# A change to a kernel

A Trainium2 kernel in Tile for eight cores. Each change is traced through the code before it is run; then its result is given, and at the end why.

## The inputs

From the reference program:

~~~python
kernel_name = 'mk_adaln_d1_jaxref_r4_b24731'
~~~

The reference program's inputs, by name, type and shape, before any split over the cores:

~~~text
L0_attn_x: bfloat16 [1, 4096, 256]
L0_attn_Wq: bfloat16 [256, 256]
L0_attn_Wk: bfloat16 [256, 256]
L0_attn_Wv: bfloat16 [256, 256]
L0_attn_Wg: bfloat16 [256, 256]
L0_attn_Wgk1: bfloat16 [256, 16]
L0_attn_Wgk2: bfloat16 [16, 256]
L0_attn_bgk2: bfloat16 [256]
L0_attn_gamma: bfloat16 [256]
L0_attn_beta: bfloat16 [256]
L0_attn_Wout: bfloat16 [256, 256]
L0_ffn_W1: bfloat16 [8, 256, 1024]
L0_ffn_b1: bfloat16 [8, 1024]
L0_ffn_W2: bfloat16 [8, 1024, 256]
L0_ffn_b2: bfloat16 [8, 256]
L0_ffn_Wr: bfloat16 [256, 8]
L0_ffn_br: bfloat16 [8]
L0_c: bfloat16 [1, 256]
L0_wmod: bfloat16 [256, 1536]
~~~

## The kernel

This version passes the check below. Parts that the changes do not touch are left out, as marked.

~~~python
import numpy as np
import ml_dtypes
from contextlib import ExitStack
import concourse.bass as bass
import concourse.tile as tile
from concourse import mybir
F32 = mybir.dt.float32
BF = mybir.dt.bfloat16
ACT = mybir.ActivationFunctionType
ALU = mybir.AluOpType
NPBF = ml_dtypes.bfloat16
GROUPS = [list(range(8))]
NOSYNC = mybir.DependencyInfo(mybir.DependencyClass.NoSync, mybir.DependencyReason.DATA)
SYNC = mybir.DependencyInfo(mybir.DependencyClass.Sync, mybir.DependencyReason.DATA)
CAP = 192
# ... lines 16 to 18 left out
def _consts():
    i = np.arange(128)
    ident = np.eye(128)
    causal = (i[:, None] <= i[None, :]).astype(np.float32)
    tri_mid = (causal - 0.5) * (-1.0 / 16)
    strict = (i[:, None] < i[None, :]).astype(np.float32)
    same = (i[:, None] // 16 == i[None, :] // 16).astype(np.float32)
    blk = (i[:, None] // 16 == np.arange(8)[None, :]).astype(np.float32)
    par = ((i[:, None] // 16) % 2 == np.arange(2)[None, :]).astype(np.float32)
# ... lines 28 to 36 left out
    coef = np.broadcast_to((coef * (-1.0 / 16)).reshape(1, 48), (128, 48))
    iota = np.broadcast_to(np.arange(1, CAP + 1)[None, :], (128, CAP))
    up = (np.arange(4)[:, None] // 2 + np.arange(8)[None, :]) % 2 == 0
    sgn = np.broadcast_to(np.where(up, 1.0, -1.0).reshape(1, 32), (128, 32))
    off = np.broadcast_to(np.where(up, 1.0, float(CAP)).reshape(1, 32), (128, 32))
    a = np.concatenate([ident, tri_mid, same, blk, par, vmask, coef], axis=1)
    b = np.concatenate([causal, strict, np.ones((128, 128)), iota, sgn, off], axis=1)
# ... lines 44 to 48 left out
def kernel(tc: tile.TileContext, ins: dict, outs: list) -> None:
# ... lines 50 to 52 left out
    T = x_d.shape[1]
    NT = T // 128
    V, S, G, P, Y = nc.vector, nc.scalar, nc.gpsimd, nc.tensor, nc.sync
# ... lines 56 to 63 left out
    def preload(name):
        p = S.preload_act_table_set(name)
# ... lines 66 to 70 left out
    def act(*a, **k):
        i = S.activation(*a, **k)
        tc.add_manual_dep(i.ins, state["pre"].ins.name, NOSYNC, reason="table order")
        state["since"].append(i)
        return i
    with ExitStack() as es:
        sb = es.enter_context(tc.sbuf_pool(name="sb", bufs=1))
        wk = es.enter_context(tc.sbuf_pool(name="wk", bufs=2))
        ps = es.enter_context(tc.psum_pool(name="ps", bufs=1))
        def pt(shape, dt, name, tag, bufs):
            return ps.tile(shape, dt, name=name, tag=tag, bufs=bufs)
        tr = lambda shape, dt, name: pt(shape, dt, name, "tr", 2)
        mm = lambda shape, dt, name: pt(shape, dt, name, "mm", 2)
        sct = lambda shape, dt, name: pt(shape, dt, name, "sc", 2)
        acct = lambda shape, dt, name: pt(shape, dt, name, "acc", 2)
# ... lines 86 to 92 left out
        S.dma_start(out=c_sb[:], in_=ins["L0_c"][0].rearrange("(k p) -> p k", p=128))
        S.dma_start(out=csta[:], in_=csta_d[:, :])
# ... lines 95 to 99 left out
        S.dma_start(out=wgk1[:], in_=kview("L0_attn_Wgk1"))
        wgk2 = sb.tile([17, 256], BF, name="wgk2")
        G.dma_start(out=wgk2[0:16, :], in_=ins["L0_attn_Wgk2"][:, :])
        G.dma_start(out=wgk2[16:17, :], in_=ins["L0_attn_bgk2"][:].unsqueeze(0))
        wq = sb.tile([128, 2, 256], BF, name="wq")
        wkv = sb.tile([128, 2, 512], BF, name="wkv")
        wg = sb.tile([128, 2, 256], BF, name="wg")
        wo = sb.tile([128, 2, 256], BF, name="wo")
        Y.dma_start(out=wkv[:, :, 0:256], in_=kview("L0_attn_Wk"))
        Y.dma_start(out=wkv[:, :, 256:512], in_=kview("L0_attn_Wv"))
        Y.dma_start(out=wq[:], in_=kview("L0_attn_Wq"))
        rank_sb = sb.tile([128, 2], F32, name="rank_sb")
        Y.dma_start(out=rank_sb[:], in_=rank_d[bass.ds(pid_y, 1), :].broadcast_to([128, 2]))
# ... lines 113 to 116 left out
        Y.dma_start(out=wo[:], in_=kview("L0_attn_Wout"))
# ... lines 118 to 121 left out
        wr = sb.tile([128, 2, 8], BF, name="wr")
        Y.dma_start(out=wr[:], in_=kview("L0_ffn_Wr"))
# ... lines 124 to 127 left out
        w1 = [sb.tile([128, 2, 1024], BF, name=f"w1_{e}") for e in range(8)]
        w2 = [sb.tile([128, 8, 256], BF, name=f"w2_{e}") for e in range(8)]
        def load_expert(e):
            a = Y.dma_start(out=w1[e][:], in_=ins["L0_ffn_W1"][e].rearrange("(k p) n -> p k n", p=128))
            b = Y.dma_start(out=w2[e][:], in_=ins["L0_ffn_W2"][e].rearrange("(b p) n -> p b n", p=128))
# ... lines 133 to 141 left out
        ident = cut(csta, 128)
        tri_mid = cut(csta, 128)
        same = cut(csta, 128)
# ... lines 145 to 150 left out
        strict = cut(cstb, 128)
        onesm = cut(cstb, 128)
        iota = cut(cstb, CAP)
        sgn = cut(cstb, 32)
        off = cut(cstb, 32)
        ENG = mybir.EngineType
        es.enter_context(manual := ExitStack())
        manual.enter_context(tc.manual_schedule(engines={ENG.PE, ENG.DVE, ENG.Activation, ENG.Pool}))
# ... lines 159 to 164 left out
        z1T = sb.tile([17, T], BF, name="z1T")
        G.memset(z1T[:], 1.0)
        R = sb.tile([128, 2, 13, 16], BF, name="R")
        G.memset(R[:], 0.0)
        st_in = sb.tile([128, 264], F32, name="st_in")
        G.memset(st_in[:], 0.0)
        lt = sb.tile([128, NT, 32], F32, name="lt")
        G.memset(lt[:], 0.0)
        onesf = sb.tile([128, 128], F32, name="onesf")
        G.memset(onesf[:], 1.0)
        Pms = [sb.tile([128, NT, 2, CAP], BF, name=f"Pm{i}") for i in range(2)]
        Pws = [sb.tile([128, NT, 2, CAP], BF, name=f"Pw{i}") for i in range(2)]
        for t in Pms + Pws:
            G.memset(t[:], 0.0)
        wps = acct([128, 512], F32, "wps")
        def spin(n, w=512):
            for i in range(n):
                P.matmul(wps[:, 0:w], warm[:, 0:128], warm[:, 0:w], start=True, stop=True)
        spin(9)
        def stats(xin, mv):
            st = wk.tile([128, 6], F32, name="st", bufs=4)
            V.bn_stats(st[:], xin)
            V.bn_aggr(mv, st[:])
        def rstd(var, rs):
            act(rs, var, ACT.Ln, bias=eps[:])
            act(rs, rs, ACT.Exp, scale=-0.5)
        mv1 = sb.tile([128, NT, 2], F32, name="mv1")
        rs1 = sb.tile([128, NT], F32, name="rs1")
        sc = sb.tile([128, 2], F32, name="sc")
        act(sc[:], c_sb[:], ACT.Exp, scale=-1.0)
        st1 = sb.tile([128, NT, 6], F32, name="st1")
        V.bn_stats(st1[:, 0, :], x_sb[:, 0, :])
        V.bn_stats(st1[:, 1, :], x_sb[:, 1, :])
        V.bn_stats(st1[:, 2, :], x_sb[:, 2, :])
        V.tensor_scalar(sc[:], sc[:], 1.0, None, ALU.add)
        V.bn_stats(st1[:, 3, :], x_sb[:, 3, :])
        V.reciprocal(sc[:], sc[:])
        for j in range(NT):
            V.bn_aggr(mv1[:, j, :], st1[:, j, :])
        scb = sb.tile([128, 2], BF, name="scb")
        V.tensor_tensor(scb[:], sc[:], c_sb[:], ALU.mult)
        rstd(mv1[:, :, 1], rs1[:])
        preload("softplus")
        xn = sb.tile([128, NT, 256], BF, name="xn")
        def ln_apply(j):
            V.tensor_scalar(xn[:, j, :], x_sb[:, j, :], mv1[:, j, 0:1], rs1[:, j : j + 1], ALU.subtract, ALU.mult)
        def mod_mm(offs):
            mp = tr([128, 2 * len(offs)], F32, "mp")
            for vi, o_ in enumerate(offs):
                for b in range(2):
                    for k in range(2):
                        P.matmul(mp[:, vi * 2 + b : vi * 2 + b + 1], wmod[:, k, o_ + b * 128 : o_ + b * 128 + 128],
                                 scb[:, k : k + 1], start=(k == 0), stop=(k == 1))
            return mp
        def tpose(g):
            tp = tr([128, 2, 2, 128], BF, "tp")
            for i in range(2):
                for k in range(2):
                    P.transpose(tp[:, k, i, :], xn[:, 2 * g + i, k * 128 : k * 128 + 128], ident)
            return tp
        mp = mod_mm((0, 256))
        hT = sb.tile([128, 2, T], BF, name="hT")
        m1 = sb.tile([128, 4], F32, name="m1")
        def h_evac(g, k, tp):
            ts = slice(g * 256, g * 256 + 256)
            if k == 0:
                V.tensor_scalar(hT[:, 0, ts], tp[:, 0].rearrange("p i t -> p (i t)"), m1[:, 2:3], m1[:, 0:1], ALU.mult, ALU.add)
            else:
                S.activation(hT[:, 1, ts], tp[:, 1].rearrange("p i t -> p (i t)"), ACT.Identity, scale=m1[:, 3:4], bias=m1[:, 1:2])
        z1p = mm([16, T], F32, "z1p")
        def z1(g):
            ts = slice(g * 256, g * 256 + 256)
            for k in (0, 1):
                P.matmul(z1p[:, ts], wgk1[:, k, :], hT[:, k, ts], start=(k == 0), stop=(k == 1))
            V.tensor_copy(z1T[0:16, ts], z1p[:, ts])
        def z2(g):
            zp = sct([128, 2, 256], F32, "zp")
            for i in range(2):
                P.matmul(zp[:, i, :], z1T[:, (g * 2 + i) * 128 : (g * 2 + i + 1) * 128], wgk2[:], start=True, stop=True)
            return zp
        def kv_proj(g, w0, tag):
            kp = tag([128, 2, 256], F32, "kp")
            for i in range(2):
                j = g * 2 + i
# ... lines 249 to 285 stand in the diff
            gp = sct([128, 2, 256], F32, "gp")
# ... lines 287 to 362 stand in the diff
        V.tensor_copy(pay[:, 0:32].rearrange("p (b v) -> p b v", b=2), pre[:, :, :, NT - 1])
        every = sb.tile([128, 8, 64], F32, name="every")
        with tc.collective(replica_groups=GROUPS, shared_outs=[every[:]], sems=1) as cc:
            (recv,) = cc.sems
            inc = cc.remote_dma_broadcast_einops(every[:], pay[:], remote_sem=recv, repeat="R p f -> S p R f")
            cc.wait_inc(recv, inc, acquire=[every[:]])
        lt_i = V.tensor_tensor(lt[:, 1:NT, :].rearrange("p c (b v) -> p b v c", b=2), pre[:, :, :, 0 : NT - 1],
                               Ds[:, :, 9:12, :].rearrange("p b c v -> p b v c"), ALU.mult)
# ... lines 371 to 389 stand in the diff
            r0 = qd * 32
            sps = sct([128, 2, 2, 128], F32, "sps")
            for b in range(2):
                P.matmul(sps[:, b].rearrange("p a t -> p (a t)"), kT[r0 : r0 + 32, b, j * 128 : j * 128 + 128],
                         qE[r0 : r0 + 32, b, j, :, :].rearrange("p a t -> p (a t)"), start=True, stop=True)
            sv = sps[:].rearrange("p b a t -> p (b a) t")
            if qd % 2 == 1:
                raw = wk.tile([128, 4, 128], BF, name="raw", bufs=3)
                S.copy(raw[:], sv)
                G.affine_select(A[:, j, qd], raw[:], [[0, 4], [1, 128]], ALU.is_ge, 0.0, base=0, channel_multiplier=-1)
            else:
                V.tensor_tensor(A[:, j, qd], sv, causal.unsqueeze(1).broadcast_to([128, 4, 128]), ALU.mult)
        def av(j):
            for qd in range(4):
                for b in range(2):
                    for a in range(2):
# ... lines 406 to 456 stand in the diff
        def expand(j, eng):
# ... lines 458 to 478 stand in the diff
        x2 = sb.tile([128, NT, 256], F32, name="x2")
        xn2 = sb.tile([128, NT, 256], BF, name="xn2")
        scs = sb.tile([128, NT, 8], F32, name="scs")
        mx = sb.tile([128, NT, 8], F32, name="mx")
        M = sb.tile([128, NT, 8], BF, name="M")
        Msg = sb.tile([128, NT, 8], BF, name="Msg")
        mv2 = sb.tile([128, NT, 2, 2], F32, name="mv2")
        rs2 = sb.tile([128, NT, 2], F32, name="rs2")
        nm2 = sb.tile([128, NT], F32, name="nm2")
        C = [dict() for _ in range(NT)]
        def s_state(j):
            if j == 1:
                score(2, 2)
                score(2, 3)
                expand(2, V)
                expand(3, G)
            if j == 2:
                av(2)
                for qd in range(4):
                    score(3, qd)
            if j == 3:
                av(3)
            for b in range(2):
                for a in range(2):
                    P.matmul(ops[j // 2][:, j % 2, b * 128 : b * 128 + 128], qE[:, b, j, a, :],
                             Sm[:, j, b].rearrange("p h v -> p (h v)"), start=False, stop=(j % 2 == 1 and b == 1 and a == 1),
                             skip_group_check=True)
        def s_o(j):
            o = wk.tile([128, 256], F32, name="o")
            V.scalar_tensor_tensor(o[:], Ep[:, j, :], 1e30, ops[j // 2][:, j % 2, :], ALU.min, ALU.mult)
            C[j]["o"] = o
            stats(o[:], mv2[:, j, 0, :])
            rstd(mv2[:, j, 0, 1:2], rs2[:, j, 0:1])
        def s_on(j):
            on = wk.tile([128, 256], BF, name="on")
            V.tensor_scalar(on[:], C[j]["o"][:], mv2[:, j, 0, 0:1], rs2[:, j, 0:1], ALU.subtract, ALU.mult)
            op2 = tr([128, 2, 128], BF, "op2")
            for k in range(2):
                P.transpose(op2[:, k, :], on[:, k * 128 : k * 128 + 128], ident)
            C[j]["op2"] = op2
        def s_y(j):
# ... lines 520 to 528 stand in the diff
        def s_st2(j):
            stats(C[j]["pr"][:], mv2[:, j, 1, :])
            rstd(mv2[:, j, 1, 1:2], rs2[:, j, 1:2])
        def s_xn2(j):
            V.tensor_scalar(nm2[:, j : j + 1], mv2[:, j, 1, 0:1], rs2[:, j, 1:2], -1.0, ALU.mult, ALU.mult)
            S.activation(xn2[:, j, :], C[j]["pr"][:], ACT.Identity, scale=rs2[:, j, 1:2], bias=nm2[:, j : j + 1])
            S.copy(x2[:, j, :], C[j]["pr"][:])
            hp2 = tr([128, 2, 128], BF, "hp2")
            for k in range(2):
                P.transpose(hp2[:, k, :], xn2[:, j, k * 128 : k * 128 + 128], ident)
            C[j]["hp2"] = hp2
        def s_rt(j):
            x2T = wk.tile([128, 2, 128], BF, name="x2T")
            S.copy(x2T[:], C[j]["hp2"][:])
            scp = tr([128, 8], F32, "scp")
            for i in range(2):
                for k in range(2):
                    P.matmul(scp[:], x2T[:, k, :], wr2[:, i, k, :], start=(i == 0 and k == 0), stop=False)
            for i in range(2):
# ... lines 548 to 557 stand in the diff
            brp = tr([1, 8], F32, "brp")
            for k in range(2):
                for i in range(2):
                    P.matmul(brp[:], sbc[:, i, k : k + 1], wr[:, k, :], start=(k == 0 and i == 0), stop=False)
            P.matmul(brp[:], ones[:, 0:1], br[:], start=False, stop=True)
            V.tensor_copy(brf[:, 0, :], brp[:])
            V.tensor_tensor(brf[:, 1, :], brp[:], brf[:, 0, :], ALU.subtract)
        brf = sb.tile([1, 2, 8], BF, name="brf")
        stages = [s_state, s_o, s_on, s_y, s_st2, s_xn2, s_rt, s_m]
        for step in range(len(stages) + NT - 1):
            if step == 5:
                router_bias()
            for j in range(NT):
# ... lines 571 to 593 stand in the diff
        def build(pr_, a):
# ... lines 595 to 638 stand in the diff
        wT = sb.tile([8, NT, 128], BF, name="wT")
# ... lines 640 to 684 stand in the diff
        with tc.collective(replica_groups=GROUPS, shared_outs=[allf[:]], sems=1) as cc:
            (recv,) = cc.sems
            inc = cc.remote_dma_broadcast_einops(allf[:], fin[:].rearrange("p j d -> p (j d)"), remote_sem=recv,
                                                 repeat="R p f -> S p R f")
            cc.wait_inc(recv, inc, acquire=[allf[:]])
        ov = out[0].rearrange("(r j p) d -> p (r j) d", p=128, j=NT)
        Y.dma_start(out=ov, in_=allf[:].rearrange("p r (j d) -> p (r j) d", d=256))
~~~

## The check

Each version is built for the chip and then run in the instruction-level simulator with its race detector on. The run must end, and the outputs must be finite and agree with the reference within bounds. A version can fail by a data race, a semaphore race, a deadlock, NaN or inf, wrong values, a read of memory that it has not written, or a refusal by the build. The simulator fills memory that was never written with NaN and refuses most reads of bytes that still belong to an earlier tile. Tile gives a tile its slot at its first write; tiles of one tag take their slots in the order in which the code first writes them, while other ready work may be reordered; a deadlock over slots is found when the kernel is built.

## Change 1, to the kernel above

~~~diff
--- before.py
+++ after.py
@@ -249,37 +249,34 @@
                 for k in range(2):
                     P.matmul(kp[:, i, :], hT[:, k, j * 128 : j * 128 + 128], wkv[:, k, w0 : w0 + 256], start=(k == 0), stop=(k == 1))
             return kp
-        ln_apply(0)
-        ln_apply(1)
+        tps = []
+        for j in range(NT):
+            ln_apply(j)
+            if j % 2 == 1:
+                tps.append(tpose(j // 2))
         V.tensor_copy(m1[:, 0:2], mp[:, 0:2])
         V.tensor_scalar(m1[:, 2:4], mp[:, 2:4], 1.0, None, ALU.add)
-        tp0 = tpose(0)
-        ln_apply(2)
-        h_evac(0, 0, tp0)
-        h_evac(0, 1, tp0)
-        ln_apply(3)
+        for g in range(2):
+            h_evac(g, 0, tps[g])
+            h_evac(g, 1, tps[g])
+        sp = sb.tile([128, NT, 256], BF, name="sp")
         z1(0)
-        tp1 = tpose(1)
-        h_evac(1, 0, tp1)
-        h_evac(1, 1, tp1)
-        spin(2, 256)
-        zp0 = z2(0)
         z1(1)
         spin(1, 256)
-        sp = sb.tile([128, NT, 256], BF, name="sp")
+        zp0 = z2(0)
         act(sp[:, 0:2, :], zp0[:], ACT.Softplus, scale=-1.0)
-        kp0 = kv_proj(0, 0, mm)
         zp1 = z2(1)
         act(sp[:, 2:4, :], zp1[:], ACT.Softplus, scale=-1.0)
         preload("natural_log_exp_and_others")
+        kp0 = kv_proj(0, 0, mm)
         k_sb = sb.tile([128, NT, 256], BF, name="k_sb")
-        V.tensor_copy(k_sb[:, 0:2, :], kp0[:])
         par = sb.tile([128, 2], F32, name="par")
         V.tensor_copy(par[:], par_b)
         blkf = sb.tile([128, 8], F32, name="blkf")
         V.tensor_copy(blkf[:], blk)
         vmf = sb.tile([128, 16], F32, name="vmf")
         V.tensor_copy(vmf[:], vmask)
+        V.tensor_copy(k_sb[:, 0:2, :], kp0[:])
         Ep = sb.tile([128, NT, 256], F32, name="Ep")
         vb = sb.tile([128, NT, 256], BF, name="vb")
         def cum(g):
@@ -287,76 +284,63 @@
             for i in range(2):
                 P.matmul(gp[:, i, :], tri_mid, sp[:, g * 2 + i, :], start=True, stop=True)
             return gp
-        vp0 = kv_proj(0, 256, acct)
+        gp0 = cum(0)
         kp1 = kv_proj(1, 0, mm)
-        gp0 = cum(0)
+        V.tensor_copy(k_sb[:, 2:4, :], kp1[:])
         gp1 = cum(1)
-        V.tensor_copy(k_sb[:, 2:4, :], kp1[:])
         tcol = tr([128, 2, 12], F32, "tcol")
         for b in range(2):
             for j in range(NT):
                 P.matmul(tcol[:, b, :], sp[:, j, b * 128 : b * 128 + 128], coef[:, j * 12 : j * 12 + 12],
                          start=(j == 0), stop=(j == NT - 1))
+        vp0 = kv_proj(0, 256, acct)
+        vp1 = kv_proj(1, 256, acct)
         ecol = sb.tile([128, 2, 12], F32, name="ecol")
-        vp1 = kv_proj(1, 256, acct)
-        mp = mod_mm((768, 1024, 512, 1280))
         act(ecol[:], tcol[:], ACT.Exp)
         Em0 = wk.tile([128, 2, 256], F32, name="Em")
         act(Em0[:], gp0[:], ACT.Exp, scale=-1.0)
         Em1 = wk.tile([128, 2, 256], F32, name="Em")
         act(Em1[:], gp1[:], ACT.Exp, scale=-1.0)
-        m2 = sb.tile([128, 8], F32, name="m2")
-        V.tensor_copy(m2[:, 0:2], mp[:, 0:2])
-        V.tensor_scalar(m2[:, 2:4], mp[:, 2:4], 1.0, None, ALU.add)
-        V.tensor_copy(m2[:, 4:8], mp[:, 4:8])
-        g1 = sb.tile([128, 4], F32, name="g1")
-        V.tensor_scalar(g1[:], m2[:, 4:8], 0.0, 2.0, ALU.is_ge, ALU.mult)
-        gq = sb.tile([128, 4], F32, name="gq")
-        V.scalar_tensor_tensor(gq[:], m2[:, 4:8], -1.0, m2[:, 4:8], ALU.mult, ALU.max)
-        V.scalar_tensor_tensor(vb[:, 0:2, :], Em0[:], 1e30, vp0[:], ALU.min, ALU.mult)
         G.tensor_tensor(R[:, :, 1:13, :], ecol[:].unsqueeze(3).broadcast_to([128, 2, 12, 16]),
                         vmf[:].unsqueeze(1).unsqueeze(1).broadcast_to([128, 2, 12, 16]), ALU.mult)
+        V.scalar_tensor_tensor(vb[:, 0:2, :], Em0[:], 1e30, vp0[:], ALU.min, ALU.mult)
         V.scalar_tensor_tensor(vb[:, 2:4, :], Em1[:], 1e30, vp1[:], ALU.min, ALU.mult)
         kT = sb.tile([128, 2, T], BF, name="kT")
+        qT = sb.tile([128, 2, T], BF, name="qT")
         qE = sb.tile([128, 2, NT, 2, 128], BF, name="qE")
-        def kT_proj(b):
+        def kq_proj(w_ap, dst):
             kp2 = mm([128, T], F32, "kp2")
             for k in range(2):
-                P.matmul(kp2[:], wkv[:, k, b * 128 : b * 128 + 128], hT[:, k, :], start=(k == 0), stop=(k == 1))
-            S.copy(kT[:, b, :], kp2[:])
-        def q_proj(b):
-            qp = mm([128, T], F32, "qp")
-            for k in range(2):
-                P.matmul(qp[:], wq[:, k, b * 128 : b * 128 + 128], hT[:, k, :], start=(k == 0), stop=(k == 1))
-            return qp[:].rearrange("p (j t) -> p j t", t=128)
-        kT_proj(0)
-        qv0 = q_proj(0)
+                P.matmul(kp2[:], w_ap(k), hT[:, k, :], start=(k == 0), stop=(k == 1))
+            S.copy(dst, kp2[:])
+        kq_proj(lambda k: wkv[:, k, 0:128], kT[:, 0, :])
+        Dc = sct([128, 2, 13, 16], F32, "Dc")
         kvp = tr([128, NT, 2, 2, 16], F32, "kvp")
         for j in range(NT):
+            if j == 2:
+                P.matmul(Dc[:].rearrange("p b c v -> p (b c v)"), same, R[:].rearrange("p b c v -> p (b c v)"), start=True, stop=True)
             for b in range(2):
                 for qd in range(4):
                     c0 = b * 128 + qd * 32
                     P.matmul(kvp[qd * 32 : qd * 32 + 32, j, b].rearrange("p a v -> p (a v)"), k_sb[:, j, c0 : c0 + 32],
                              vb[:, j, c0 : c0 + 32], start=True, stop=True)
+        Ds = sb.tile([128, 2, 13, 16], F32, name="Ds")
+        S.copy(Ds[:], Dc[:])
         act(Ep[:, 0:2, :], gp0[:], ACT.Exp)
         act(Ep[:, 2:4, :], gp1[:], ACT.Exp)
-        Dc = sct([128, 2, 13, 16], F32, "Dc")
-        P.matmul(Dc[:].rearrange("p b c v -> p (b c v)"), same, R[:].rearrange("p b c v -> p (b c v)"), start=True, stop=True)
-        Ds = sb.tile([128, 2, 13, 16], F32, name="Ds")
-        S.copy(Ds[:], Dc[:])
-        S.activation(qE[:, 0, :, 1, :], qv0, ACT.Copy, scale=par[:, 1:2])
-        kT_proj(1)
+        kq_proj(lambda k: wkv[:, k, 128:256], kT[:, 1, :])
+        kq_proj(lambda k: wq[:, k, 0:128], qT[:, 0, :])
+        kq_proj(lambda k: wq[:, k, 128:256], qT[:, 1, :])
         pay = sb.tile([128, 64], F32, name="pay")
         kve = sb.tile([128, NT, 2, 16], F32, name="kve")
         V.tensor_scalar(kve[:], kvp[:, :, :, 0, :], par[:, 0:1], None, ALU.mult)
-        V.tensor_scalar(gq[:], gq[:], 0.25, None, ALU.max)
+        d0 = sb.tile([128, 2, 16, NT], F32, name="d0")
+        V.tensor_copy(d0[:], Ds[:, :, 0:4, :].rearrange("p b c v -> p b v c"))
         kvx = sb.tile([128, NT, 2, 16], F32, name="kvx")
         V.scalar_tensor_tensor(kvx[:], kvp[:, :, :, 1, :], par[:, 1:2], kve[:], ALU.mult, ALU.add)
-        d0 = sb.tile([128, 2, 16, NT], F32, name="d0")
-        V.tensor_copy(d0[:], Ds[:, :, 0:4, :].rearrange("p b c v -> p b v c"))
+        V.tensor_scalar(pay[:, 32:64].rearrange("p (b v) -> p b v", b=2), Ds[:, :, 12, :], rank_sb[:, 0:1], None, ALU.mult)
         d1 = sb.tile([128, 2, 16, NT], F32, name="d1")
         V.tensor_tensor(d1[:], kvx[:].rearrange("p j b v -> p b v j"), Ds[:, :, 8:12, :].rearrange("p b c v -> p b v c"), ALU.mult)
-        V.tensor_scalar(pay[:, 32:64].rearrange("p (b v) -> p b v", b=2), Ds[:, :, 12, :], rank_sb[:, 0:1], None, ALU.mult)
         pre = sb.tile([128, 2, 16, NT], F32, name="pre")
         V.tensor_tensor_scan(pre[:].rearrange("p b v c -> p (b v c)"), d0[:].rearrange("p b v c -> p (b v c)"),
                              d1[:].rearrange("p b v c -> p (b v c)"), 0.0, ALU.mult, ALU.add)
@@ -371,19 +355,10 @@
         for e in range(EARLY, 8):
             for d in load_expert(e):
                 tc.add_manual_dep(d.ins, lt_i.ins.name, SYNC, reason="weights after the state exchange")
-        wrf = sb.tile([128, 2, 8], F32, name="wrf")
-        wr2 = sb.tile([128, 2, 2, 8], BF, name="wr2")
-        for k in range(2):
-            G.tensor_scalar(wrf[:, k, :], wr[:, k, :], m2[:, 2 + k : 3 + k], None, ALU.mult)
-        G.tensor_copy(wr2[:, 0], wrf[:])
-        G.tensor_tensor(wr2[:, 1], wrf[:], wr2[:, 0], ALU.subtract)
-        sbc = sb.tile([128, 2, 2], BF, name="sbc")
-        G.tensor_copy(sbc[:, 0, :], m2[:, 0:2])
-        G.tensor_tensor(sbc[:, 1, :], m2[:, 0:2], sbc[:, 0, :], ALU.subtract)
-        V.tensor_scalar(qE[:, 0, :, 0, :], qv0, par[:, 0:1], None, ALU.mult)
-        qv1 = q_proj(1)
-        S.activation(qE[:, 1, :, 1, :], qv1, ACT.Copy, scale=par[:, 1:2])
-        V.tensor_scalar(qE[:, 1, :, 0, :], qv1, par[:, 0:1], None, ALU.mult)
+        for b in range(2):
+            qv = qT[:, b, :].rearrange("p (j t) -> p j t", t=128)
+            for a in range(2):
+                V.tensor_scalar(qE[:, b, :, a, :], qv, par[:, a : a + 1], None, ALU.mult)
         A = sb.tile([128, NT, 4, 4, 128], BF, name="A", tag="big")
         ops = [acct([128, 2, 256], F32, f"op{g}") for g in range(NT // 2)]
         def score(j, qd):
@@ -406,51 +381,63 @@
                         h = b * 8 + qd * 2 + a
                         P.matmul(ops[j // 2][:, j % 2, h * 16 : h * 16 + 16], A[:, j, qd, b * 2 + a, :], vb[:, j, h * 16 : h * 16 + 16],
                                  start=(j % 2 == 0 and qd == 0 and b == 0 and a == 0), stop=False, skip_group_check=True)
-        V.scalar_tensor_tensor(g1[:], g1[:], -1.0, gq[:], ALU.add, ALU.mult)
-        cols = sb.tile([128, 68], F32, name="cols")
-        ug = sb.tile([128, 2, T], BF, name="ug")
-        ub = sb.tile([128, 2, T], BF, name="ub")
-        gpps, ths = [], []
+        mp = mod_mm((768, 1024, 512, 1280))
+        m2 = sb.tile([128, 8], F32, name="m2")
+        V.tensor_copy(m2[:], mp[:])
+        V.tensor_scalar(m2[:, 2:4], m2[:, 2:4], 1.0, None, ALU.add)
+        g1 = sb.tile([128, 4], F32, name="g1")
+        V.tensor_scalar(g1[:], m2[:, 4:8], 0.0, 2.0, ALU.is_ge, ALU.mult)
+        gq = sb.tile([128, 4], F32, name="gq")
+        V.scalar_tensor_tensor(gq[:], m2[:, 4:8], -1.0, m2[:, 4:8], ALU.mult, ALU.max)
+        ths, gbf = [], []
+        gpps = []
         for b in range(2):
             gpp = mm([128, T], F32, "gpp")
             for k in range(2):
                 P.matmul(gpp[:], wg[:, k, b * 128 : b * 128 + 128], hT[:, k, :], start=(k == 0), stop=(k == 1))
-            th = wk.tile([128, T], F32, name="th")
-            act(th[:], gpp[:], ACT.Exp, scale=-1.0)
             gpps.append(gpp)
-            ths.append(th)
         score(0, 0)
         score(0, 1)
+        for b in range(2):
+            th = wk.tile([128, T], F32, name="th")
+            act(th[:], gpps[b][:], ACT.Exp, scale=-1.0)
+            gc = wk.tile([128, T], BF, name="gc")
+            S.copy(gc[:], gpps[b][:])
+            ths.append(th)
+            gbf.append(gc)
+        V.tensor_scalar(gq[:], gq[:], 0.25, None, ALU.max)
+        V.scalar_tensor_tensor(g1[:], g1[:], -1.0, gq[:], ALU.add, ALU.mult)
+        dgf = sb.tile([128, 4, 128], F32, name="dgf")
+        for i in range(4):
+            G.tensor_scalar(dgf[:, i, :], ident, g1[:, i : i + 1], None, ALU.mult)
+        score(0, 2)
+        score(0, 3)
+        cols = sb.tile([128, 68], F32, name="cols")
         cp = tr([128, 68], BF, "cp")
         P.transpose(cp[:], rows[:], ident[0:68, 0:68])
         V.tensor_copy(cols[:], cp[:])
-        for b in range(2):
-            V.tensor_scalar(ths[b][:], ths[b][:], 1e30, None, ALU.min)
-        score(0, 2)
-        for b in range(2):
-            act(ths[b][:], ths[b][:], ACT.Ln, bias=1.0)
-        score(0, 3)
-        for b in range(2):
-            act(ths[b][:], ths[b][:], ACT.Exp, scale=-1.0)
+        gbp = tr([128, 512], F32, "gbp")
+        P.matmul(gbp[:], onesf[:], dgf[:].rearrange("p i f -> p (i f)"), start=True, stop=True)
         evt = sb.tile([128, 64, 8], F32, name="evt")
         V.tensor_copy(evt[:], every[:].rearrange("p r c -> p c r"))
         ef = evt[:].rearrange("p c r -> p (c r)")
-        dgf = sb.tile([128, 4, 128], F32, name="dgf")
-        for i in range(2):
-            V.tensor_scalar(dgf[:, i, :], ident, g1[:, i : i + 1], None, ALU.mult)
         V.tensor_tensor_scan(st_in[:, 1:257], ef[:, 256:512], ef[:, 0:256], 0.0, ALU.mult, ALU.add)
-        for i in range(2, 4):
-            V.tensor_scalar(dgf[:, i, :], ident, g1[:, i : i + 1], None, ALU.mult)
+        for b in range(2):
+            V.tensor_scalar(ths[b][:], ths[b][:], 1e30, None, ALU.min)
         sS = sb.tile([128, 32], F32, name="sS")
         V.tensor_scalar(sS[:].unsqueeze(2), st_in[:, 0:256].rearrange("p (v r) -> p v r", r=8)[:, :, bass.ds(pid_v, 1)],
                         rank_sb[:, 0:1], None, ALU.mult)
         score(1, 0)
         score(1, 1)
+        gab = sb.tile([128, 2, 256], F32, name="gab")
+        S.copy(gab[:].rearrange("p i f -> p (i f)"), gbp[:])
+        gb_b = gab[:, 1, :]
+        for b in range(2):
+            act(ths[b][:], ths[b][:], ACT.Ln, bias=1.0)
         sd = sb.tile([128, NT, 32], F32, name="sd")
         V.tensor_tensor(sd[:].rearrange("p c (b v) -> p c b v", b=2), Ds[:, :, 4:8, :].rearrange("p b c v -> p c b v"),
                         sS[:].rearrange("p (b v) -> p b v", b=2).unsqueeze(1).broadcast_to([128, NT, 2, 16]), ALU.mult)
-        gbp = tr([128, 512], F32, "gbp")
-        P.matmul(gbp[:], onesf[:], dgf[:].rearrange("p i f -> p (i f)"), start=True, stop=True)
+        score(1, 2)
         V.tensor_tensor(sd[:], sd[:], lt[:], ALU.add)
         Sm = sb.tile([128, NT, 2, 8, 16], BF, name="Sm")
         blk_b = blkf[:].unsqueeze(1).unsqueeze(3).broadcast_to([128, 2, 8, 16])
@@ -458,21 +445,22 @@
             eng.tensor_tensor(Sm[:, j], sd[:, j, :].rearrange("p (b v) -> p b v", b=2).unsqueeze(2).broadcast_to([128, 2, 8, 16]),
                               blk_b, ALU.mult)
         av(0)
-        score(1, 2)
+        score(1, 3)
+        wga = sb.tile([128, 2, 256], BF, name="wga")
+        for k in range(2):
+            G.tensor_tensor(wga[:, k, :], wo[:, k, :], gab[:, 0, :], ALU.mult)
         expand(0, V)
-        gab = sb.tile([128, 2, 256], F32, name="gab")
-        S.copy(gab[:].rearrange("p i f -> p (i f)"), gbp[:])
-        gb_b = gab[:, 1, :]
-        score(1, 3)
+        expand(1, G)
+        sg = sb.tile([128, 2, T], BF, name="sg")
+        for b in range(2):
+            sig = wk.tile([128, T], BF, name="sig")
+            act(sig[:], ths[b][:], ACT.Exp, scale=-1.0)
+            V.tensor_tensor(sg[:, b, :], sig[:], gbf[b][:], ALU.mult)
         wos = sb.tile([128, 2, 256], BF, name="wos")
+        wob = sb.tile([128, 2, 256], BF, name="wob")
         for k in range(2):
-            G.tensor_tensor(wos[:, k, :], wo[:, k, :], gab[:, 0, :], ALU.mult)
-        expand(1, G)
-        for b in range(2):
-            sg = wk.tile([128, T], BF, name="sg")
-            V.tensor_tensor(sg[:], ths[b][:], gpps[b][:], ALU.mult)
-            V.tensor_scalar(ug[:, b, :], sg[:], cols[:, 64 + b : 65 + b], None, ALU.mult)
-            V.tensor_scalar(ub[:, b, :], sg[:], cols[:, 66 + b : 67 + b], None, ALU.mult)
+            S.activation(wos[:, k, :], wga[:, k, :], ACT.Copy, scale=cols[:, 64 + k : 65 + k])
+            S.activation(wob[:, k, :], wga[:, k, :], ACT.Copy, scale=cols[:, 66 + k : 67 + k])
         score(2, 0)
         score(2, 1)
         av(1)
@@ -520,9 +508,9 @@
             pr = (mm if j % 2 == 0 else sct)([128, 256], F32, "pr")
             P.matmul(pr[:], ident, x_sb[:, j, :], start=True, stop=False)
             for k in range(2):
-                P.matmul(pr[:], ub[:, k, j * 128 : j * 128 + 128], wos[:, k, :], start=False, stop=False)
+                P.matmul(pr[:], sg[:, k, j * 128 : j * 128 + 128], wob[:, k, :], start=False, stop=False)
             yT = wk.tile([128, 2, 128], BF, name="yT")
-            V.tensor_tensor(yT[:], C[j]["op2"][:], ug[:, :, j * 128 : j * 128 + 128], ALU.mult)
+            V.tensor_tensor(yT[:], C[j]["op2"][:], sg[:, :, j * 128 : j * 128 + 128], ALU.mult)
             for k in range(2):
                 P.matmul(pr[:], yT[:, k, :], wos[:, k, :], start=False, stop=(k == 1))
             C[j]["pr"] = pr
@@ -548,10 +536,17 @@
                 P.matmul(scp[:], ones[:], brf[:, i, :], start=False, stop=(i == 1))
             C[j]["scp"] = scp
         def s_m(j):
+            V.max(mx[:, j, :], C[j]["scp"][:])
             V.tensor_copy(scs[:, j, :], C[j]["scp"][:])
-            V.max(mx[:, j, :], scs[:, j, :])
-            V.scalar_tensor_tensor(Msg[:, j, :], scs[:, j, :], mx[:, j, 1:2], sgn[:, j * 8 : j * 8 + 8], ALU.is_ge, ALU.mult)
-            V.tensor_scalar(M[:, j, :], scs[:, j, :], mx[:, j, 1:2], None, ALU.is_ge)
+        wrf = sb.tile([128, 2, 8], F32, name="wrf")
+        wr2 = sb.tile([128, 2, 2, 8], BF, name="wr2")
+        for k in range(2):
+            G.tensor_scalar(wrf[:, k, :], wr[:, k, :], m2[:, 2 + k : 3 + k], None, ALU.mult)
+        G.tensor_copy(wr2[:, 0], wrf[:])
+        G.tensor_tensor(wr2[:, 1], wrf[:], wr2[:, 0], ALU.subtract)
+        sbc = sb.tile([128, 2, 2], BF, name="sbc")
+        G.tensor_copy(sbc[:, 0, :], m2[:, 0:2])
+        G.tensor_tensor(sbc[:, 1, :], m2[:, 0:2], sbc[:, 0, :], ALU.subtract)
         b2g = sb.tile([8, 256], BF, name="b2g")
         G.tensor_tensor(b2g[:], b2[:], gab[0:8, 1, :], ALU.mult)
         def router_bias():
@@ -571,23 +566,24 @@
                 if 0 <= step - j < len(stages):
                     stages[step - j](j)
         preload("gelu_apprx_tanh_and_others")
+        V.tensor_tensor(M[:], scs[:], mx[:, :, 1:2].broadcast_to([128, NT, 8]), ALU.is_ge)
+        V.tensor_tensor(Msg[:], M[:], sgn.rearrange("p (j e) -> p j e", j=NT), ALU.mult)
+        tot = tr([128, 4, 8], F32, "tot")
+        P.matmul(tot[:, 0:2, :], strict, M[:, 2:4, :], start=True, stop=False, skip_group_check=True)
+        P.matmul(tot[:, 1, :], onesm, M[:, 2, :], start=False, stop=False, skip_group_check=True)
+        for j in range(2):
+            P.matmul(tot[:, 0:2, :], onesm, M[:, j : j + 1, :].broadcast_to([128, 2, 8]), start=False, stop=False, skip_group_check=True)
         pos = tr([128, NT, 8], F32, "pos")
         pf = pos[:].rearrange("p j e -> p (j e)")
         P.matmul(pf, strict, Msg[:].rearrange("p j e -> p (j e)"), start=True, stop=False, skip_group_check=True)
         P.matmul(pf, ident, off, start=False, stop=False, skip_group_check=True)
         for h in range(2):
             P.matmul(pos[:, 2 * h + 1, :], onesm, Msg[:, 2 * h, :], start=False, stop=(h == 1), skip_group_check=True)
-        tot = tr([128, 4, 8], F32, "tot")
-        P.matmul(tot[:, 0:2, :], strict, M[:, 2:4, :], start=True, stop=False, skip_group_check=True)
-        P.matmul(tot[:, 1, :], onesm, M[:, 2, :], start=False, stop=False, skip_group_check=True)
-        for j in range(2):
-            P.matmul(tot[:, 0:2, :], onesm, M[:, j : j + 1, :].broadcast_to([128, 2, 8]), start=False, stop=False, skip_group_check=True)
         Mv = sb.tile([128, NT, 8], F32, name="Mv")
         G.tensor_copy(Mv[:, 0:2, :], M[:, 0:2, :])
         V.scalar_tensor_tensor(Mv[:, 2:4, :], tot[:, 0:2, :], float(CAP), M[:, 2:4, :], ALU.is_lt, ALU.mult)
         q1 = sb.tile([128, NT, 8], F32, name="q1")
         V.tensor_tensor(q1[:], pos[:], Mv[:], ALU.mult)
-        manual.close()
         def win(j, a):
             o_ = 0 if (j // 2 + a) % 2 == 0 else CAP - WIN
             return slice(o_, o_ + WIN)
@@ -595,44 +591,94 @@
             for j in range(NT):
                 e = pr_ * 2 + a
                 V.tensor_scalar(Pms[pr_ % 2][:, j, a, win(j, a)], iota[:, win(j, a)], q1[:, j, e : e + 1], None, ALU.is_equal)
+        def build_w(pr_, a):
+            for j in range(NT):
+                e = pr_ * 2 + a
+                V.tensor_scalar(Pws[pr_ % 2][:, j, a, win(j, a)], iota[:, win(j, a)], q1[:, j, e : e + 1], wgt[:, j, e : e + 1],
+                                ALU.is_equal, ALU.mult)
+        hgs, hids, PTs, ys = {}, {}, {}, {}
         def gather(pr_, a):
             hgp = tr([128, 2, CAP], F32, "hgp")
             for k in range(2):
                 for j in range(NT):
                     P.matmul(hgp[:, k, win(j, a)], xn2[:, j, k * 128 : k * 128 + 128], Pms[pr_ % 2][:, j, a, win(j, a)],
                              start=(j == 0), stop=(j == NT - 1), skip_group_check=True)
-            hg = wk.tile([128, 2, CAP], BF, name="hg")
+            hg = wk.tile([128, 2, CAP], BF, name="hg", bufs=3)
             V.tensor_scalar(hg[:, 0, :], hgp[:, 0, :], m2[:, 2:3], m2[:, 0:1], ALU.mult, ALU.add)
-            S.activation(hg[:, 1, :], hgp[:, 1, :], ACT.Identity, scale=m2[:, 3:4], bias=m2[:, 1:2])
-            return hg
-        def expert_up(e, hg):
-            hid = wk.tile([128, 8, CAP], BF, name="hid", bufs=3)
-            for b in range(0, 8, 2):
-                hp = mm([128, 2, CAP], F32, "hp")
-                for i in range(2):
-                    for k in range(2):
-                        P.matmul(hp[:, i, :], w1[e][:, k, (b + i) * 128 : (b + i + 1) * 128], hg[:, k, :], start=(k == 0), stop=(k == 1))
-                for i in range(2):
-                    act(hid[:, b + i, :], hp[:, i, :], ACT.Gelu_apprx_tanh, bias=cols[:, e * 8 + b + i : e * 8 + b + i + 1])
-            return hid
+            if pr_ == 0:
+                S.activation(hg[:, 1, :], hgp[:, 1, :], ACT.Identity, scale=m2[:, 3:4], bias=m2[:, 1:2])
+            else:
+                V.tensor_scalar(hg[:, 1, :], hgp[:, 1, :], m2[:, 3:4], m2[:, 1:2], ALU.mult, ALU.add)
+            hgs[pr_ * 2 + a] = hg
+        def up(e, b):
+            if b == 0:
+                hids[e] = wk.tile([128, 8, CAP], BF, name="hid", bufs=4)
+            hg, hid = hgs[e], hids[e]
+            hp = mm([128, 2, CAP], F32, "hp")
+            for i in range(2):
+                for k in range(2):
+                    P.matmul(hp[:, i, :], w1[e][:, k, (b + i) * 128 : (b + i + 1) * 128], hg[:, k, :], start=(k == 0), stop=(k == 1))
+            for i in range(2):
+                act(hid[:, b + i, :], hp[:, i, :], ACT.Gelu_apprx_tanh, bias=cols[:, e * 8 + b + i : e * 8 + b + i + 1])
+        def rows_of(s):
+            return range(2, 4) if s == 1 else range(NT)
+        def ptrans(pr_, s):
+            Pf = Pws[pr_ % 2][:].rearrange("p j a c -> p j (a c)")
+            ptp = tr([128, NT, 128], BF, "ptp")
+            for j in rows_of(s):
+                P.transpose(ptp[:, j, :], Pf[:, j, s * 128 : s * 128 + 128], ident)
+            PT = wk.tile([128, NT, 128], BF, name="PT", bufs=4)
+            jl = slice(rows_of(s)[0], NT)
+            V.tensor_copy(PT[:, jl, :], ptp[:, jl, :])
+            PTs[s] = PT
+        def down(pr_, s):
+            e0 = pr_ * 2
+            yp = sct([128, 256], F32, "yp")
+            if s == 1:
+                for a in range(2):
+                    for b in range(8):
+                        P.matmul(yp[a * 64 : a * 64 + 64, :], hids[e0 + a][:, b, 128 - a * 128 : 192 - a * 128], w2[e0 + a][:, b, :],
+                                 start=(b == 0), stop=(b == 7))
+            else:
+                a, c0 = (0, 0) if s == 0 else (1, 64)
+                for b in range(8):
+                    P.matmul(yp[:], hids[e0 + a][:, b, c0 : c0 + 128], w2[e0 + a][:, b, :], start=(b == 0), stop=(b == 7))
+            y = wk.tile([128, 256], BF, name="y", bufs=3)
+            V.tensor_tensor(y[:], yp[:], gb_b, ALU.mult)
+            ys[s] = y
+        def scatter(pr_, s):
+            for j in rows_of(s):
+                last = pr_ == 3 and ((j < 2 and s == 2) or (j >= 2 and s == 1))
+                P.matmul(accs[j // 2][:, j % 2, :], PTs[s][:, j, :], ys[s][:], start=False, stop=last, skip_group_check=True)
         build(0, 0)
-        hg0 = gather(0, 0)
+        gather(0, 0)
         build(0, 1)
-        hg1 = gather(0, 1)
         dlt = sb.tile([128, NT, 1], F32, name="dlt")
         V.tensor_tensor(dlt[:], mx[:, :, 0:1], mx[:, :, 1:2], ALU.subtract)
         act(dlt[:], dlt[:], ACT.Tanh, scale=0.5)
+        up(0, 0)
+        gather(0, 1)
         wA = sb.tile([128, NT, 2], F32, name="wA")
         V.tensor_scalar(wA[:, :, 0:1], dlt[:], 0.5, 0.5, ALU.mult, ALU.add)
         V.tensor_scalar(wA[:, :, 1:2], dlt[:], -0.5, 0.5, ALU.mult, ALU.add)
         top1 = sb.tile([128, NT, 8], F32, name="top1")
         V.tensor_tensor(top1[:], scs[:], mx[:, :, 0:1].broadcast_to([128, NT, 8]), ALU.is_ge)
+        up(0, 2)
         w_t = sb.tile([128, NT, 8], F32, name="w_t")
         V.tensor_tensor(w_t[:], M[:], top1[:], ALU.subtract)
         V.tensor_tensor(w_t[:], w_t[:], wA[:, :, 1:2].broadcast_to([128, NT, 8]), ALU.mult)
         V.tensor_tensor(top1[:], top1[:], wA[:, :, 0:1].broadcast_to([128, NT, 8]), ALU.mult)
+        wgt = sb.tile([128, NT, 8], F32, name="wgt")
+        V.tensor_tensor(wgt[:], w_t[:], top1[:], ALU.add)
         wbf = sb.tile([128, NT, 8], BF, name="wbf")
-        V.tensor_tensor(wbf[:], w_t[:], top1[:], ALU.add)
+        V.tensor_copy(wbf[:], wgt[:])
+        build_w(0, 0)
+        build(1, 0)
+        up(0, 4)
+        gather(1, 0)
+        up(0, 6)
+        build_w(0, 1)
+        build(1, 1)
         wTp = sct([8, NT, 128], BF, "wTp")
         for j in range(NT):
             P.transpose(wTp[:, j, :], wbf[:, j, :], ident)
@@ -640,45 +686,49 @@
         V.tensor_copy(wT[:], wTp[:])
         accs = [acct([128, 2, 256], F32, f"acc{i}") for i in range(2)]
         fin = sb.tile([128, NT, 256], BF, name="fin")
+        up(1, 0)
         for j in range(NT):
             P.matmul(accs[j // 2][:, j % 2, :], wT[:, j, :], b2g[:], start=(j % 2 == 0), stop=False, skip_group_check=True)
+        up(1, 2)
+        ptrans(0, 0)
+        up(1, 4)
+        ptrans(0, 2)
+        gather(1, 1)
+        up(1, 6)
         for pr_ in range(4):
-            if pr_ > 0:
-                build(pr_, 0)
-                hg0 = gather(pr_, 0)
-                build(pr_, 1)
-                hg1 = gather(pr_, 1)
-            hids = [expert_up(pr_ * 2, hg0), expert_up(pr_ * 2 + 1, hg1)]
-            Pp, Pw = Pms[pr_ % 2], Pws[pr_ % 2]
-            for j in range(NT):
-                for a in range(2):
-                    e = pr_ * 2 + a
-                    G.tensor_scalar(Pw[:, j, a, win(j, a)], Pp[:, j, a, win(j, a)], wbf[:, j, e : e + 1], None, ALU.mult)
-            Pf = Pw[:].rearrange("p j a c -> p j (a c)")
-            for s in (0, 2, 1):
-                js = range(2, 4) if s == 1 else range(NT)
-                ptp = tr([128, NT, 128], BF, "ptp")
-                for j in js:
-                    P.transpose(ptp[:, j, :], Pf[:, j, s * 128 : s * 128 + 128], ident)
-                PT = wk.tile([128, NT, 128], BF, name="PT")
-                jl = slice(js[0], NT)
-                V.tensor_copy(PT[:, jl, :], ptp[:, jl, :])
-                yp = sct([128, 256], F32, "yp")
-                for b in range(8):
-                    if s == 0:
-                        P.matmul(yp[:], hids[0][:, b, 0:128], w2[pr_ * 2][:, b, :], start=(b == 0), stop=(b == 7))
-                    elif s == 2:
-                        P.matmul(yp[:], hids[1][:, b, 64:192], w2[pr_ * 2 + 1][:, b, :], start=(b == 0), stop=(b == 7))
-                if s == 1:
-                    for a in range(2):
-                        for b in range(8):
-                            P.matmul(yp[a * 64 : a * 64 + 64, :], hids[a][:, b, 128 - a * 128 : 192 - a * 128], w2[pr_ * 2 + a][:, b, :],
-                                     start=(b == 0), stop=(b == 7))
-                y = wk.tile([128, 256], BF, name="y")
-                V.tensor_tensor(y[:], yp[:], gb_b, ALU.mult)
-                for j in js:
-                    last = pr_ == 3 and ((j < 2 and s == 2) or (j >= 2 and s == 1))
-                    P.matmul(accs[j // 2][:, j % 2, :], PT[:, j, :], y[:], start=False, stop=last, skip_group_check=True)
+            e1 = pr_ * 2 + 2
+            U = (lambda i: up(e1 + i // 4, (i % 4) * 2)) if pr_ < 3 else (lambda i: None)
+            more = pr_ < 2
+            U(0)
+            down(pr_, 0)
+            U(1)
+            ptrans(pr_, 1)
+            if more:
+                build(pr_ + 2, 0)
+            U(2)
+            down(pr_, 2)
+            scatter(pr_, 0)
+            U(3)
+            if more:
+                gather(pr_ + 2, 0)
+                build(pr_ + 2, 1)
+            U(4)
+            scatter(pr_, 2)
+            if pr_ < 3:
+                build_w(pr_ + 1, 0)
+                build_w(pr_ + 1, 1)
+            U(5)
+            down(pr_, 1)
+            U(6)
+            if pr_ < 3:
+                ptrans(pr_ + 1, 0)
+            if more:
+                gather(pr_ + 2, 1)
+            U(7)
+            scatter(pr_, 1)
+            if pr_ < 3:
+                ptrans(pr_ + 1, 2)
+        manual.close()
         for i in range(2):
             V.tensor_tensor(fin[:, i * 2 : i * 2 + 2, :], accs[i][:], x2[:, i * 2 : i * 2 + 2, :], ALU.add)
         allf = sb.tile([128, 8, NT * 256], BF, name="allf", tag="big")
~~~

### Trace

1. Hunks in diff order.
 - Front end: all four `ln_apply` calls and both `tpose` calls come first, then the `m1` evacuation, `h_evac`, `z1` and `z2`. Tags `tr`, `mm` and `sc` are touched, with `sp` and `k_sb`.
 - Gate and KV: the `cum`, `kv_proj` and `tcol` order changes. `mod_mm((768, ...))` moves later. `kT_proj`/`q_proj` become `kq_proj`, which adds `qT`. `Dc` (tag `sc`) moves into the `kvp` loop, and `S.copy(Ds[:], Dc[:])` moves before the two `Ep` activations.
 - After the exchange: the router weights move later and `qE` is built from `qT`.
 - Score section: `gc`, `gab`, `wga`, `wob`, `sig` and `sg` replace `ug`/`ub`. The order of `score` and `expand` shifts.
 - `s_y`: reads `sg`, `wob` and `wos`.
 - `s_m`: takes the max from PSUM. `M` and `Msg` are computed after the loop, and `tot` comes before `pos`.
 - Expert loop: becomes a software pipeline with `hg` bufs 3, `hid` bufs 4, `PT` bufs 4, `y` bufs 3. `manual.close()` moves behind it.

2. Hunk 1, tag `tr`, two slots. First writes in order are `mp`, `tps[0]`, `tps[1]`. `tps[1]` needs the slot of `mp`, whose readers `V.tensor_copy(m1[:, 0:2], mp[:, 0:2])` and the next `V.tensor_scalar` stand later in the code. Can PE block the engine that frees it? On DVE those reads follow `ln_apply(3)`, which needs only `x_sb`, `mv1` and `rs1`. DVE therefore reaches them without `tps[1]`, and the slot comes free. Closed by `V.tensor_scalar(m1[:, 2:4], mp[:, 2:4], ...)`.

3. Tag `mm` at the front: `z1p`, `kp0`, `kp1`. `kp1` needs `z1p`, which is read by the copies in `z1(0)` and `z1(1)` ahead of `kp0` on DVE. `kp0` is evacuated before `kp1` on DVE as well. Tag `acc`: `wps`, `vp0`, `vp1`. `vp1` needs `wps`, whose last printed write is `spin(1, 256)`, earlier on PE. Both tags close.

4. Tag `sc`, two slots by `sct = lambda ...: pt(shape, dt, name, "sc", 2)`. Each of these tiles needs one bank: `zp` and `gp` are 2 x 256 x 4 = 2048 bytes, and `Dc` is 2 x 13 x 16 x 4 = 1664 bytes. First writes in the new order:
 - `zp0`: slot 0.
 - `zp1`: slot 1.
 - `gp0`: slot 0, after the first Softplus has read `zp0`.
 - `gp1`: slot 1, after the second Softplus has read `zp1`.
 - `Dc`: fifth, so it needs `gp0` or `gp1` to be released.

5. Who reads `gp0` and `gp1`? Activation reads each one twice: `act(Em0[:], gp0[:], ACT.Exp, scale=-1.0)` and its `Em1` twin, then `act(Ep[:, 0:2, :], gp0[:], ACT.Exp)` and `act(Ep[:, 2:4, :], gp1[:], ACT.Exp)`. Each release waits for the last accessor, which is the `Ep` line.

6. Is the `Ep` line reachable before `Dc` is written? The new text on Activation, in code order, is: `ecol`, `Em0`, `Em1`, the `S.copy(dst, kp2[:])` of `kT[:, 0, :]`, `S.copy(Ds[:], Dc[:])`, then the two `Ep` activations. The Ds copy reads `Dc`, so it waits for `P.matmul(Dc[:]..., same, R[:]...)`. That matmul is the first write of `Dc` and waits for a slot of `sc`. The slot waits for an `Ep` activation, which stands behind the Ds copy on Activation. The cycle is Ds copy → Dc matmul → release of `gp0` (or `gp1`) → Ep activation → Ds copy.

7. Could Activation run `Ep` first? The code is inside `tc.manual_schedule(engines={ENG.PE, ENG.DVE, ENG.Activation, ENG.Pool})`, entered before the front end and closed only at `manual.close()`, far below. Activation is in that set, so its order is taken as the written one; the Trainium skill describes ScalarE's queue as strict FIFO, so an issued Ds copy cannot be passed. Were the scheduler free on Activation, the ready `Ep` lines could go ahead and the cycle would dissolve; that is the one reservation.

8. Does the old order show the same cycle? There, both `act(Ep...)` lines stand before `Dc = sct(...)`, its matmul and the Ds copy. Both `gp` tiles are therefore released before Activation meets anything that needs `Dc`. The swap of these lines is what creates the cycle. PE is also held: with `if j == 2:` the Dc matmul blocks the `kvp` matmuls of j = 2 and 3.

9. Middle hunks, `tr`: `tcol`, `kvp`, the second `mp`, `cp`, `gbp`. `mp` takes `tcol` after the `ecol` activation. `cp` takes `kvp` after `kve` and `kvx`. `gbp` takes `mp` after the `m2` copy. Each reader is ahead on its engine. `V.tensor_tensor(sg[:, b, :], sig[:], gbf[b][:], ALU.mult)` has both operands in SBUF, each written before. `G.tensor_tensor(wga...)` reads `gab` in SBUF, legal for GpSimd, which cannot touch PSUM.

10. Algebra of `s_y`: formerly `ub = sg*cols[66+b]` met `wo*gab`. Now `sg` meets `wob = wga*cols[66+k]`. The per-partition factor moves along the contraction index, so the sum is the same up to rounding. `yT` with `wos` likewise.

11. Expert pipeline. `hg` bufs 3: at `pr_ = 0`, `gather(2, 0)` makes `hg` 4 and takes the slot of `hg` 1, whose last `up(1, 6)` is earlier on PE. `gather(2, 1)` makes `hg` 5 and takes `hg` 2, finished at `U(3)`. `hid` bufs 4: at `pr_ = 1`, `U(0)` takes the slot of `hids[0]`, last read by `down(0, 1)`. `PT`: `ptrans(pr_ + 1, 0)` replaces `PTs[0]` after `scatter(pr_, 0)`. At `pr_ = 3` `U` is empty and the `last` flags still fall on s = 2 and s = 1. Nothing here fails.

12. Weighing. The `sc` cycle in steps 4 to 7 depends only on written order and the two-slot count, not on timing, and it comes early, ahead of the exchange and the experts. No other fault was found. A deadlock over slots is forecast, to be found when the kernel is built: the Dc matmul waits for a `gp` slot that only the `Ep` activations behind the Ds copy can free.

Verdict before the run: it deadlocks (chance of passing: 7 in 100).

### Result

The version deadlocked.

~~~text
concourse.bass_interp.DeadlockException: Deadlock detected!
Tile Dc_334 (needed by I-352, InstMatmult from kernel.py::321) is waiting for a slot of tag 'sc' of pool 'ps' (bufs=2); all of that tag's slots are held by gp_287, gp_296.
If the tiles on a line above must be live at the same time, raise bufs= for their tag or give some of them another tag.
Core 0, ins I-353, InstMatmult from kernel.py::325 deadlocked waiting for instruction I-352, InstMatmult from kernel.py::321 to start in instruction I-353
Core 0, ins I-354, InstMatmult from kernel.py::325 deadlocked waiting for instruction I-353, InstMatmult from kernel.py::325 to start in instruction I-354
Core 0, ins I-355, InstMatmult from kernel.py::325 deadlocked waiting for instruction I-353, InstMatmult from kernel.py::325 to start in instruction I-355
Core 0, ins I-357, InstMatmult from kernel.py::325 deadlocked waiting for instruction I-355, InstMatmult from kernels/tile_own_c
~~~

## Trying a fix

Step 6 found it: `Dc_334`, needed by I-352, waits for tag `sc` (bufs=2), held by `gp_287` and `gp_296`. The repair must put both `Ep` activations ahead of the `Ds` copy on Activation; the early `Dc` matmul can stay. The message is cut after I-357.

~~~diff
--- before.py
+++ after.py
@@ -326,7 +326,7 @@
                              vb[:, j, c0 : c0 + 32], start=True, stop=True)
         Ds = sb.tile([128, 2, 13, 16], F32, name="Ds")
-        S.copy(Ds[:], Dc[:])
         act(Ep[:, 0:2, :], gp0[:], ACT.Exp)
         act(Ep[:, 2:4, :], gp1[:], ACT.Exp)
+        S.copy(Ds[:], Dc[:])
         kq_proj(lambda k: wkv[:, k, 128:256], kT[:, 1, :])
         kq_proj(lambda k: wq[:, k, 0:128], qT[:, 0, :])
~~~

The `Ep` activations need only `gp0` and `gp1`, so they run before Activation meets `Dc`; a slot comes free, and the matmul and the copy follow. No tile or byte is added. Later rotations of `hg`, `hid`, `PT` and `y` recount clean. What may remain hidden is a slot cycle behind left-out lines, or the extra bf16 rounding of `sig`, `gc` and `wga` shifting routing choices. A pass is likely. Chance of passing: 83 in 100.

The patched version passed the check.

The run confirms the cause and that no second fault stops the check; the patched version was not run on a chip. The patch cures the fault, giving up the change's early `Ds` copy while the early `Dc` matmul stays. The forecast's "need only `gp0` and `gp1`" is too narrow: `act` also ties each activation to the table preload, already ahead. The feared extra rounding stayed within bounds. The try's "must put both `Ep` activations ahead" is too strict: by the slot rule, one of them ahead of the `Ds` copy would release one `gp` tile, and `Dc` needs only one slot; that variant was not run.

## Why change 1 failed

The rule is the code's and Tile's: a slot of a two-slot tag comes free only after its tile's last accessor, and `tc.manual_schedule` keeps Activation in written order. A reader of the fifth tile must therefore not stand on that engine ahead of the last readers of both tiles that hold the slots; at least one of the two must be released without waiting for it. Before the change, both `act(Ep...)` lines preceded `Dc`, its matmul and `S.copy(Ds[:], Dc[:])`, and that order protected these lines.

On a chip. The build stops while the instructions are being ordered, so no program exists and nothing reaches a chip.

The trace in hindsight. Steps 4 to 6 decided it: the slot count for `sc` and the written order on Activation. Two entries of step 1 are false: it lists `gab` and `sg` among the tiles that replace `ug`/`ub`, but the old code has both. The change only moves `gab`, and it turns `sg` from a work tile for each `b` into one tile that holds both; the cause does not rest on them. Step 7's reservation, that a free scheduler might run the `Ep` lines first, does not apply, as the reported deadlock shows. Step 3's last printed write of `wps` before `vp1` is the last one in the code, because no line from the `wps` tile to `vp1` is left out. Steps 9 to 11 found no second fault, which agrees with the patched version passing, since it alters only the place of the `Ds` copy.

To carry over. When a change moves a tile's consumer earlier on an engine in a manual schedule, list the earlier tiles of that tag and check that the last reader of the one whose slot is needed does not wait behind the moved consumer.
